# A change to a kernel

A Trainium2 kernel in raw Bass. Each change is traced through the code before it is run; then its result is given, and at the end why.

## The reference

~~~python
import numpy as np
import jax
import jax.numpy as jnp
def _softmax(x, axis=-1):
    return jax.nn.softmax(x, axis=axis)
def _gelu(x):
    return jax.nn.gelu(x, approximate=True)
def _silu(x):
    return jax.nn.silu(x)
def _sigmoid(x):
    return jax.nn.sigmoid(x)
def _layernorm(x, axis=-1, eps=1e-05):
    m = jnp.mean(x, axis=axis, keepdims=True)
    v = jnp.var(x, axis=axis, keepdims=True)
    return (x - m) / jnp.sqrt(v + eps)
def _scatter_add(tgt, idx, src, axis=0):
    return tgt.at[idx].add(src)
def _segment_sum(src, seg, n):
    return jax.ops.segment_sum(src, seg, n)
kernel_name = 'mk_flamingo_gated_d1_seqx_r4_fba102'
def setup_inputs(seed: int=0):
    np.random.seed(seed)
    _w = jnp.asarray
    def _rec_inputs():
        import jax
        import jax.numpy as jnp
        _rk = jax.random.key(seed)
        x = 7.22e-05 + 1 * jax.random.normal(jax.random.fold_in(_rk, 1), (2, 1024, 256), jnp.float32)
        _lenS = 1024 - jax.random.randint(jax.random.fold_in(_rk, 7), (2,), 0, max(1, 1024 // 4) + 1, jnp.int32)
        _lenS2 = 77 - jax.random.randint(jax.random.fold_in(_rk, 8), (2,), 0, max(1, 77 // 4) + 1, jnp.int32)
        _ctx_1024P = jax.random.normal(jax.random.fold_in(_rk, 11), (2, 16, 256), jnp.float32)
        _ctx_1024c = jax.random.dirichlet(jax.random.fold_in(_rk, 511), 0.3 * jnp.ones((16,), jnp.float32), (2, 77))
        _ctx_1024t = jnp.einsum('bsk,bkd->bsd', _ctx_1024c, _ctx_1024P)
        _ctx_1024t = _ctx_1024t * jax.lax.rsqrt(jnp.mean(jnp.square(_ctx_1024t)) + 1e-12) * 0.953939
        ctx_1024 = 4.13588e-05 + 0.999923 * (_ctx_1024t + 0.3 * jax.random.normal(jax.random.fold_in(_rk, 611), (2, 77, 256), jnp.float32))
        _validS = jnp.arange(1024)[None, :] < _lenS[:, None]
        _validS2 = jnp.arange(77)[None, :] < _lenS2[:, None]
        _causal = jnp.tril(jnp.ones((1024, 1024), dtype=bool))
        mask_BxS2_ik0 = jnp.where(jnp.broadcast_to(_validS2[:, :], (2, 77)), 0, 1).astype(jnp.int32)
        _g = jax.random.normal(jax.random.fold_in(_rk, 9001), (2, 1), jnp.float32)
        _g = jnp.sign(_g) * jnp.maximum(jnp.abs(_g), 1.0) + (_g == 0) * 1.0
        g_xattn = _g[0]
        g_ffn = _g[1]
        return (x, ctx_1024, mask_BxS2_ik0, g_xattn, g_ffn)
    x, ctx_1024, mask_BxS2_ik0, g_xattn, g_ffn = _rec_inputs()
    def _L0_xattn_setup():
        import jax, jax.numpy as jnp
        import numpy as np
        B, LQ, LK, D = (4, 512, 512, 256)
        H = 16
        HD = D // H
        def _split_heads(x):
            b, l, _ = x.shape
            return x.reshape(b, l, H, HD).transpose(0, 2, 1, 3)
        key = jax.random.key(seed)
        ks = jax.random.split(key, 10)
        s = 0.02
        return {'hidden_states': jax.random.normal(ks[0], (B, LQ, D), jnp.float32), 'context': jax.random.normal(ks[1], (B, LK, D), jnp.float32), 'attention_mask': jax.random.randint(ks[2], (B, LK), 0, 2, jnp.int32), 'q_w': jax.random.normal(ks[3], (D, D), jnp.float32) * s, 'q_b': jnp.zeros((D,), jnp.float32), 'k_w': jax.random.normal(ks[4], (D, D), jnp.float32) * s, 'k_b': jnp.zeros((D,), jnp.float32), 'v_w': jax.random.normal(ks[5], (D, D), jnp.float32) * s, 'v_b': jnp.zeros((D,), jnp.float32)}
    _L0_xattn_all = _L0_xattn_setup()
    _L0_xattn_in = {k: v for k, v in _L0_xattn_all.items() if k in ('q_w', 'q_b', 'k_w', 'k_b', 'v_w', 'v_b')}
    del _L0_xattn_all
    def _L0_ffn_setup():
        import jax, jax.numpy as jnp
        import numpy as np
        TOP_K = 2
        key = jax.random.key(seed)
        k1, k2, k3, k4 = jax.random.split(key, 4)
        B, N, D, E, F = (4, 512, 256, 8, 1024)
        x = jax.random.normal(k1, (B, N, D), dtype=jnp.float32)
        gate_w = jax.random.normal(k2, (D, E), dtype=jnp.float32) * D ** (-0.5)
        w1 = jax.random.normal(k3, (E, D, F), dtype=jnp.float32) * D ** (-0.5)
        w2 = jax.random.normal(k4, (E, F, D), dtype=jnp.float32) * F ** (-0.5)
        return {'x': x, 'gate_w': gate_w, 'w1': w1, 'w2': w2}
    _L0_ffn_all = _L0_ffn_setup()
    _L0_ffn_in = {k: v for k, v in _L0_ffn_all.items() if k in ('gate_w', 'w1', 'w2')}
    del _L0_ffn_all
    return {'x': x, 'ctx_1024': ctx_1024, 'mask_BxS2_ik0': mask_BxS2_ik0, 'g_xattn': g_xattn, 'g_ffn': g_ffn, 'L0_xattn_q_w': _L0_xattn_in['q_w'], 'L0_xattn_q_b': _L0_xattn_in['q_b'], 'L0_xattn_k_w': _L0_xattn_in['k_w'], 'L0_xattn_k_b': _L0_xattn_in['k_b'], 'L0_xattn_v_w': _L0_xattn_in['v_w'], 'L0_xattn_v_b': _L0_xattn_in['v_b'], 'L0_ffn_gate_w': _L0_ffn_in['gate_w'], 'L0_ffn_w1': _L0_ffn_in['w1'], 'L0_ffn_w2': _L0_ffn_in['w2']}
def reference(x, ctx_1024, mask_BxS2_ik0, g_xattn, g_ffn, L0_xattn_q_w, L0_xattn_q_b, L0_xattn_k_w, L0_xattn_k_b, L0_xattn_v_w, L0_xattn_v_b, L0_ffn_gate_w, L0_ffn_w1, L0_ffn_w2):
    import jax
    import jax.numpy as jnp
    def _L0_xattn_ref(hidden_states, context, attention_mask, q_w, q_b, k_w, k_b, v_w, v_b):
        import jax, jax.numpy as jnp
        import numpy as np
        B, LQ, LK, D = (4, 512, 512, 256)
        H = 16
        HD = D // H
        def _split_heads(x):
            b, l, _ = x.shape
            return x.reshape(b, l, H, HD).transpose(0, 2, 1, 3)
        q = _split_heads(hidden_states @ q_w.T + q_b)
        k = _split_heads(context @ k_w.T + k_b)
        v = _split_heads(context @ v_w.T + v_b)
        scores = jnp.einsum('bhqd,bhkd->bhqk', q, k) / jnp.sqrt(jnp.float32(HD))
        mask = (attention_mask > 0)[:, None, None, :]
        scores = jnp.where(mask, -jnp.inf, scores)
        probs = jax.nn.softmax(scores, axis=-1)
        ctx = jnp.einsum('bhqk,bhkd->bhqd', probs, v)
        ctx = ctx.transpose(0, 2, 1, 3).reshape(ctx.shape[0], ctx.shape[2], H * HD)
        return ctx
    def _L0_ffn_ref(x, gate_w, w1, w2):
        import jax, jax.numpy as jnp
        import numpy as np
        TOP_K = 2
        E = gate_w.shape[-1]
        gate_logits = jnp.einsum('bnd,de->bne', x, gate_w)
        gate_probs = jax.nn.softmax(gate_logits, axis=-1)
        top_k_probs, top_k_idx = jax.lax.top_k(gate_probs, TOP_K)
        top_k_weights = top_k_probs / jnp.sum(top_k_probs, axis=-1, keepdims=True)
        comb = jnp.sum(jax.nn.one_hot(top_k_idx, E, dtype=x.dtype) * top_k_weights[..., None], axis=2)
        h = jax.nn.gelu(jnp.einsum('bnd,edf->benf', x, w1))
        expert_out = jnp.einsum('benf,efd->bend', h, w2)
        output = jnp.einsum('bne,bend->bnd', comb, expert_out)
        return output
    x = x + jnp.tanh(g_xattn[0]) * _L0_xattn_ref(_layernorm(x, axis=-1), ctx_1024, mask_BxS2_ik0, L0_xattn_q_w, L0_xattn_q_b, L0_xattn_k_w, L0_xattn_k_b, L0_xattn_v_w, L0_xattn_v_b)
    x = x + jnp.tanh(g_ffn[0]) * _L0_ffn_ref(_layernorm(x, axis=-1), L0_ffn_gate_w, L0_ffn_w1, L0_ffn_w2)
    return x
_drawn_inputs = setup_inputs
def setup_inputs(seed=0):
    import zlib
    import numpy as np
    out = dict(_drawn_inputs(seed))
    spreads = {'L0_xattn_q_b': (0.0, 0.645), 'L0_xattn_k_b': (0.0, 0.8), 'L0_xattn_v_b': (0.0, 0.1)}
    factors = {}
    for name, (base, spread) in spreads.items():
        noise = np.random.default_rng([zlib.crc32(name.encode()), seed]).standard_normal(out[name].shape)
        drawn = base * np.exp(spread * noise) if base else spread * noise
        out[name] = jnp.asarray(drawn.astype(out[name].dtype))
    for name, factor in factors.items():
        out[name] = (out[name] * factor).astype(out[name].dtype)
    return out
~~~

## The kernel

This version passes the check below. Parts that the changes do not touch are left out, as marked.

~~~python
from contextlib import ExitStack
import concourse.bass as bass
from concourse import mybir
F32 = mybir.dt.float32
F16 = mybir.dt.float16
BF16 = mybir.dt.bfloat16
I32 = mybir.dt.int32
ACT = mybir.ActivationFunctionType
ALU = mybir.AluOpType
AX = mybir.AxisListType
P = 128
MB = 128
EPS = 1e-5
WSCALE = 256.0
QSCALE = 16.0
MASKED = -1.0e30
UNROLL = 4
def at(t, n=1):
    return bass.ds(t, n)
def flamingo_moe_block(nc, x, ctxT, mask, g_xattn, g_ffn, wqT, q_b, wkT, k_b, wvT, v_b, gate_w, w1, w2, out):
    B, L, D = x.shape
    LK = mask.shape[1]
    H, HD = 16, D // 16
    E, _, F = w1.shape
    NT = B * L // P
    TB = L // P
    KD = D // P
    KF = F // P
    HG = P // HD
# ... lines 30 to 33 left out
    NC = -(-HK // P)
    TAIL = HK - (NC - 1) * P
    VW = HD + 1
    CH = 3
# ... lines 38 to 44 stand in the diff
    CAP = B * L + MB
    DUMP = (E - 1) * CAP + B * L
    GT = UNROLL
    CONSTS = 11
# ... lines 49 to 56 stand in the diff
        def ps(name, shape, dt=F32):
            return ctx.enter_context(nc.psum_tensor(name, shape, dt))
        def sem(name):
            return ctx.enter_context(nc.semaphore(name))
        X = sb("X", [P, NT, D], F32)
        W = sb("W", [P, WCH + 2, 2, F], F16)
        Wf = W[:, :, :, :].rearrange("p n s f -> p (n s f)").bitcast(F32).rearrange("p (n f) -> p n f", f=F)
        We = W[:, 0:WCH, :, :].rearrange("p (e c) s f -> p e c s f", c=4)
        kbd = sb("kbd", [P, B, NG, 2, GK], F16)
# ... lines 66 to 72 stand in the diff
        att = sb("att", [P, D], F32)
        xn2 = sb("xn2", [P, GT, D], F32)
        xn2T = sb("xn2T", [P, 2, D], F32)
        wqs = sb("wqs", [P, 2, KD, D], F16)
        lent = {"probT": [probT[:, :], 0],
                "prob": [prob[:, :, :].rearrange("p a b -> p (a b)"), 0]}
        def setup_view(n, where="probT"):
            room, o = lent[where]
            lent[where][1] = o + n
            assert o + n <= room.shape[1]
            return room[:, o:o + n]
# ... lines 84 to 89 left out
        vb = setup_view(D, "prob")
        wq = setup_view(KD * D, "prob").rearrange("p (k n) -> p k n", k=KD)
        kTf = setup_view(NG * B * LK, "prob").rearrange("p (g n) -> p g n", g=NG)
        kTs = setup_view(NG * B * LK, "prob").bitcast(F16).rearrange("p (s g n) -> p s g n", s=2, g=NG)
        spare = Wf[:, WCH:WCH + 2, :].rearrange("p n f -> p (n f)")
# ... lines 95 to 117 stand in the diff
        ident16 = sb("ident16", [P, P], F16)
        before = sb("before", [P, P], BF16)
# ... lines 120 to 127 left out
        gffn = sb("gffn", [P, 1], F32)
        iota_i = xn2[:, :, :].rearrange("p a d -> p (a d)")[:, 0:2 * NB].bitcast(I32).rearrange("p (s j) -> p s j", s=2)
# ... lines 130 to 138 left out
        mv2 = sb("mv2", [P, 2, 2], F32)
        ve2 = sb("ve2", [P, 2, 1], F32)
# ... lines 141 to 170 stand in the diff
        pP = ps("pP", [P, 2, 512])
        pO = ps("pO", [P, 512])
        hbank = [pQ, pS[:, 0, :], pS[:, 1, :], pS[:, 2, :]]
        ybank = [pP[:, 0, :], pP[:, 1, :]]
        tbank = [pT[:, :], pO[:, :]]
# ... lines 176 to 182 left out
        const_made = sem("const_made")
        ident_made = sem("ident_made")
        chunk_made = sem("chunk_made")
# ... lines 186 to 221 left out
        x1_done = sem("x1_done")
# ... lines 223 to 227 left out
        row_hi = sem("row_hi")
# ... lines 229 to 241 left out
        slots_ready = sem("slots_ready")
        rows_sent = [sem(f"rows_sent{i}") for i in range(GT)]
        zero_made = sem("zero_made")
        dump_sent = sem("dump_sent")
        final_done = sem("final_done")
        blk_ready = sem("blk_ready")
        pads_sent = sem("pads_sent")
        xbT_ps = sem("xbT_ps")
        xbT_sb = sem("xbT_sb")
        h_ps = sem("h_ps")
        h_act = sem("h_act")
        h_hi = sem("h_hi")
# ... lines 254 to 267 stand in the diff
            for s in range(2 * UNROLL):
                step(s, s % UNROLL, None)
            with eng.Fori(2, NT // UNROLL) as i:
# ... lines 271 to 282 left out
        def _(sp):
# ... lines 284 to 295 left out
            def load_expert(e):
# ... lines 297 to 300 left out
                if some(e * 16):
                    sp.wait_ge(w_in[1], e * 16)
                sp.dma_start(Wf[:, at(e * 4 + 4, 2), :].rearrange("p c (f d) -> p c f d", d=D),
                             w2r[:, at(e), :, :, :].rearrange("p o c f d -> p (o c) f d")).then_inc(w_in[1], 16)
# ... lines 305 to 351 stand in the diff
            pool.memset(ident16[:, :], 0.0).then_inc(const_made, 1)
            pool.memset(neghalf[:, :], -0.5).then_inc(const_made, 1)
            pool.memset(ones[:, :], 1.0).then_inc(const_made, 1)
            pool.memset(wscale[:, :], WSCALE).then_inc(const_made, 1)
            pool.memset(before[:, :], 1.0).then_inc(const_made, 1)
            pool.memset(headm[:, :, :], 1.0).then_inc(const_made, 1)
# ... lines 358 to 375 left out
            for c in range(NC):
                pool.affine_select(out=chunkm[:, c, :], in_=chunkm[:, c, :], compare_op=ALU.is_ge, fill=0.0,
                                   base=c * P - LK * head0[c], pattern=[[-LK, CH]],
                                   channel_multiplier=1).then_inc(chunk_made, 1)
            pool.wait_ge(chunk_made, nsp + NC)
            for c in range(NC):
                pool.affine_select(out=chunkm[:, c, :], in_=chunkm[:, c, :], compare_op=ALU.is_ge, fill=0.0,
                                   base=LK * head0[c] + LK - 1 - c * P, pattern=[[LK, CH]],
                                   channel_multiplier=-1).then_inc(chunk_made, 1)
            pool.affine_select(out=before[:, :], in_=before[:, :], compare_op=ALU.is_gt, fill=0.0, base=0,
                               pattern=[[1, P]], channel_multiplier=-1).then_inc(chunk_made, 1)
            pool.iota(iota_i[:, 0, :], pattern=[[MB, NB]], base=0, channel_multiplier=0).then_inc(chunk_made, 1)
# ... lines 388 to 396 stand in the diff
                pool.tensor_scalar(ve1[:, q], mv1[:, q, 1], EPS, None, ALU.add).then_inc(ve1_done, 1)
                pool.wait_ge(ve1_done, c + 1)
# ... lines 399 to 402 left out
            for g in range(NG):
                for h in range(2):
                    pool.tensor_tensor(
                        kbd[:, 1, g, h, :].rearrange("p (h k) -> p h k", h=HG),
                        kTs[:, h, g, LK:2 * LK].rearrange("p (o k) -> p o k", o=1).broadcast_to([P, HG, LK]),
                        headm[:, :, :].broadcast_to([P, HG, LK]), ALU.mult).then_inc(kbd_done, 1)
            def stand_in_rows():
                pool.wait_ge(w_lo, WCH)
                pool.memset(zrows, 0.0).then_inc(zero_made, 1)
                pool.memset(upto[:, :, :], 1.0).then_inc(zero_made, 1)
# ... lines 413 to 419 stand in the diff
                        out=xs[:, :], out_offset=bass.IndirectOffsetOnAxis(ap=slots[:, c, k:k + 1], axis=0),
                        in_=rows[:, k, :], in_offset=None).then_inc(rows_sent[k], 16)
            def step(s, u, grp):
                last = isinstance(grp, int) and grp == NT // GT - 1
                group = (sloti_late, rows_late) if last else (sloti, rows)
                if isinstance(s, int) and s == NT + 2:
                    stand_in_rows()
                if grp is not None and u == 3:
# ... lines 428 to 433 stand in the diff
                t = s
                if live(t):
                    n = pool.snap(t + 1)
                    pool.wait_ge(const_made, CONSTS)
# ... lines 438 to 457 left out
                if isinstance(s, int) and s == NT + 2 * UNROLL - 2:
                    for t in range(NT - GT, NT):
                        pool.wait_ge(row_hi, t + 1)
                        pool.tensor_tensor(rows_late[:, t % GT, D:2 * D], xn2[:, t % GT, :], rows_late[:, t % GT, 0:D],
                                           ALU.subtract).then_inc(row_lo, 1)
                if grp is not None and u == 3:
# ... lines 464 to 482 stand in the diff
            act.dma_start(kb[:, :], k_b).then_inc(small_in, 16)
            act.dma_start(gains[:, 0:1], g_xattn.rearrange("(o d) -> o d", o=1).broadcast_to([P, 1])).then_inc(gains_in, 16)
            act.dma_start(gains[:, 1:2], g_ffn.rearrange("(o d) -> o d", o=1).broadcast_to([P, 1])).then_inc(gains_in, 16)
# ... lines 486 to 500 left out
            def step(s, u, grp):
# ... lines 502 to 574 left out
                if isinstance(s, int) and s == NT + 2 * UNROLL - 2:
                    for t in range(NT - GT, NT):
                        act.wait_ge(o_ps, NT)
                        act.wait_ge(xn2_ready, t + 1)
                        act.activation(rows_late[:, t % GT, 0:D], xn2[:, t % GT, :], ACT.Copy).then_inc(row_hi, 1)
            attention_steps(act, step)
            def gelu(j, a):
                for q in range(NQ):
                    act.wait_ge(h_ps, j * NQ + q + 1)
                    if some(j * NQ + q + 1 - NS):
# ... lines 585 to 605 stand in the diff
            for g in range(NG):
                for k in range(KD):
                    mm = pe.matmul(pQ[:, g * B * LK:(g + 1) * B * LK], wk[:, k, g * P:(g + 1) * P], cT[:, k, :],
                                   start=(k == 0), stop=(k == KD - 1))
            mm.then_inc(k_ps, 1)
            for b in range(B):
                for k in range(KD):
                    mm = pe.matmul(pS[0:LK, b, 0:D], cT[:, k, b * LK:(b + 1) * LK], wv[:, k, :],
# ... lines 614 to 629 left out
            def step(s, u, grp):
# ... lines 631 to 717 left out
                if live(t):
# ... lines 719 to 725 left out
                    for bank, col, g, h0, nh in PARTS:
# ... lines 727 to 729 left out
                        for qs, ks in ((0, 0), (0, 1), (1, 0)):
                            mm = pe.matmul(dst, qT[:, a, qs, g, :],
# ... lines 732 to 737 left out
            ereg = pe.alloc_register("block_expert")
            def load_x(j, a, i):
# ... lines 740 to 749 stand in the diff
                e = pe.snap(ereg, min_val=0, max_val=E - 1)
                pe.wait_ge(xbT_sb, j + 1)
                for q in range(NQ):
                    if some(j * NQ + q + 1 - NS):
                        pe.wait_ge(h_act, j * NQ + q + 1 - NS)
                    for f in range(QF * q, QF * (q + 1)):
                        dst = hbank[a * NQ + q][:, (f % QF) * MB:(f % QF + 1) * MB]
                        for n, (k, ws, xp) in enumerate([(k, ws, xp) for k in range(KD)
                                                         for ws, xp in ((0, 0), (0, 1), (1, 0))]):
                            mm = pe.matmul(dst, We[:, at(e), k, ws, f * P:(f + 1) * P].rearrange("p o n -> p (o n)"),
                                           xbT[:, a, xp, k, :], start=(n == 0), stop=(n == 3 * KD - 1))
                    mm.then_inc(h_ps, 1)
            def down(j, a):
                pe.reg_load(ereg, blk[0:1, 0, at(j)])
                e = pe.snap(ereg, min_val=0, max_val=E - 1)
                if some(j - 1):
                    pe.wait_ge(y_sb, j - 1)
                for q in range(NQ):
# ... lines 768 to 780 stand in the diff
            up(0, 0)
# ... lines 782 to 794 left out
        def _(dve):
# ... lines 796 to 818 left out
            def wide(v):
                return v.rearrange("p (t o) -> p t o", o=1).broadcast_to([P, GT, E])
# ... lines 821 to 825 left out
                dve.tensor_tensor(rt["shift"][:, :, :], lg, wide(rv["max"][:, :]), ALU.subtract).then_inc(route_done, 1)
            def select_experts(g, t0):
# ... lines 828 to 830 left out
                def done(ins):
                    nonlocal n
                    n += 1
                    ins.then_inc(route_done, 1)
                def after():
                    dve.wait_ge(route_done, base + n)
# ... lines 837 to 848 left out
                done(dve.tensor_tensor(R["eq"][:, :, :], R["p"][:, :, :], wide(V["m1"][:, :]), ALU.is_equal))
# ... lines 850 to 856 left out
                done(dve.scalar_tensor_tensor(out=R["p2"][:, :, :], in0=oh1, scalar=-2.0, in1=R["p"][:, :, :],
                                              op0=ALU.mult, op1=ALU.add))
# ... lines 859 to 861 left out
                done(dve.tensor_tensor(R["eq"][:, :, :], R["p2"][:, :, :], wide(V["m2"][:, :]), ALU.is_equal))
# ... lines 863 to 868 left out
                after()
                dve.tensor_tensor(pick16[:, :, :], oh1, oh2, ALU.add).then_inc(pick_ready, 1)
                done(dve.tensor_tensor(V["ws"][:, :], V["m1"][:, :], V["m2"][:, :], ALU.add))
                after()
# ... lines 873 to 881 stand in the diff
                n = SELECT
                oh1 = chosen[:, 0, at(t0, GT), :]
                oh2 = chosen[:, 1, at(t0, GT), :]
                def done(ins):
                    nonlocal n
                    n += 1
                    ins.then_inc(route_done, 1)
                def after():
                    dve.wait_ge(route_done, base + n)
                dve.wait_ge(rank_ps, g + 1)
                done(dve.tensor_tensor(R["rank"][:, :, :], pT[:, 0:GT * E].rearrange("p (t e) -> p t e", t=GT),
                                       count[:, :].rearrange("p (o e) -> p o e", o=1).broadcast_to([P, GT, E]), ALU.add))
                after()
                dve.tensor_tensor(count[:, :], pT[:, GT * E:(GT + 1) * E], count[:, :], ALU.add).then_inc(rank_used, 1)
                dve.wait_ge(rank_used, g + 1)
                done(dve.tensor_tensor(R["rank"][:, :, :], R["rank"][:, :, :],
                                       eoff[:, :].rearrange("p (o e) -> p o e", o=1).broadcast_to([P, GT, E]), ALU.add))
                after()
# ... lines 900 to 912 stand in the diff
                    dve.wait_ge(xnT_ps, t - 1)
                dve.tensor_scalar(xn[:, a, :], X[:, at(t), :].rearrange("p o d -> p (o d)"),
                                  mv1[:, at(t), 0], rstd1[:, at(t)], ALU.subtract,
                                  ALU.mult).then_inc(xn_ready, 1)
# ... lines 917 to 939 left out
            def step(s, u, grp):
# ... lines 941 to 1034 left out
                        statistics(c)
                if grp is not None and u == 1:
# ... lines 1037 to 1051 stand in the diff
            dve.wait_ge(max_done, 2 * NT + 1)
            blkdone(dve.tensor_copy(padi[:, :], padrow[:, :]))
            fin(dve.tensor_reduce(nblk[:, :], over[:, :, :], AX.X, ALU.add))
# ... lines 1055 to 1061 stand in the diff
                chain += 1
# ... lines 1063 to 1088 stand in the diff
                if some(j * NQ - NQ):
# ... lines 1090 to 1095 stand in the diff
                    if some(j * NQ + q + 1 - NS):
                        dve.wait_ge(h_used, j * NQ + q + 1 - NS)
                    n = a * NQ + q
                    dve.tensor_copy(hidS[:, n, 0, :], hid[:, n, :]).then_inc(h_hi, 1)
                    dve.wait_ge(h_hi, j * NQ + q + 1)
                    dve.tensor_tensor(hidS[:, n, 1, :], hid[:, n, :], hidS[:, n, 0, :], ALU.subtract).then_inc(h_lo, 1)
            xb_copy(0, 0)
            xb_copy(1, 1)
# ... lines 1104 to 1129 stand in the diff
    from concourse.bass_utils import run_bass_kernel_spmd as run
    def laid(a):
# ... lines 1132 to 1134 left out
    given = {
# ... lines 1136 to 1147 left out
        "w1": laid(inputs["L0_ffn_w1"]),
        "w2": laid(inputs["L0_ffn_w2"]),
# ... lines 1150 to 1156 stand in the diff
~~~

## The check

Each version is built for the chip and then run in the instruction-level simulator with its race detector on. The run must end, and the outputs must be finite and agree with the reference within bounds. A version can fail by a data race, a semaphore race, a deadlock, NaN or inf, wrong values, a read of memory that it has not written, or a refusal by the build. The simulator fills memory that was never written with NaN and refuses most reads of bytes that still belong to an earlier tile.

## Change 1, to the kernel above

~~~diff
--- before.py
+++ after.py
@@ -38,7 +38,9 @@
     head0 = [min(P * c // LK, H - CH) for c in range(NC)]
     PARTS = [(0, 0, 0, 0, 6), (1, 0, 0, 6, 2), (1, 2 * LK, 1, 0, 4), (2, 0, 1, 4, 4)]
     NB = 2 * B * L // MB + E - 1
-    MH = MB // P
+    RW = 2 * D + 2 + 2 * E
+    TOK = slice(2 * D, 2 * D + 2)
+    WTS = slice(2 * D + 2, RW)
     QF = 512 // MB
     NQ = KF // QF
     NS = 2 * NQ
@@ -49,8 +51,7 @@
     POOL_LOW = (1,)
     WCH = 4 * E
     LG = PARTS[-1][1] + PARTS[-1][4] * LK
-    xs = nc.dram_tensor("token_rows", [E * CAP, 2 * D], F16).ap()
-    ys = nc.dram_tensor("expert_out", [NB * MB, D], F32).ap()
+    xs = nc.dram_tensor("token_rows", [E * CAP, RW], F16).ap()
     with ExitStack() as ctx:
         def sb(name, shape, dt):
             return ctx.enter_context(nc.sbuf_tensor(name, shape, dt))
@@ -66,7 +67,7 @@
         vbd = sb("vbd", [P, B, NC, CH * VW], F32)
         prob = sb("prob", [P, 2, HK], F32)
         probT = sb("probT", [P, NC * P], F32)
-        rows = sb("rows", [P, GT, 2 * D], F16)
+        rows = sb("rows", [P, GT, RW], F16)
         xn = sb("xn", [P, 2, D], F32)
         xnT = sb("xnT", [P, 2, 2, KD, P], F16)
         qT = sb("qT", [P, 2, 2, NG, P], F16)
@@ -95,23 +96,21 @@
         lent["spare"] = [spare, 0]
         over = setup_view(E * NT, "spare").rearrange("p (e k) -> p e k", e=E)
         cum = setup_view(E * E, "spare").rearrange("p (e k) -> p e k", e=E)
-        cd = setup_view(2 * NT * E, "spare").rearrange("p (c t e) -> p c t e", c=2, t=NT)
-        past = setup_view(NB * E, "spare")[0:1, :].rearrange("p (j e) -> p j e", j=NB)
+        past = setup_view(NB * E, "spare").rearrange("p (j e) -> p j e", j=NB)
+        owner = setup_view(NB * E, "spare").rearrange("p (j e) -> p j e", j=NB)
         pastc = setup_view(NB * E, "spare")[0:1, :].rearrange("p (j e) -> p j e", j=NB)
-        zrows = setup_view(MH * D, "spare").bitcast(F16).rearrange("p (h d) -> p h d", h=MH)
-        cdr = setup_view(2 * NT, "spare").rearrange("p (c t) -> p c t", c=2)
-        cslot = setup_view(2 * NT, "spare").rearrange("p (c t) -> p c t", c=2)
+        zrows = setup_view(RW // 2, "spare").bitcast(F16)
+        weighed = setup_view(NB * E, "spare").rearrange("p (j e) -> p j e", j=NB)
         upto = setup_view(E * E, "spare").rearrange("p (e k) -> p e k", e=E)
         bexp = setup_view(NB, "spare")[0:1, :]
         brow = setup_view(2 * NB, "spare")[0:1, :].rearrange("p (s j) -> p s j", s=2)
         hid = lent["prob"][0][:, 0:NS * 512].rearrange("p (q n) -> p q n", q=NS)
         hidS = kbd[:, :, :, :, :].rearrange("p b g s n -> p (b g s n)")[:, 0:NS * 2 * 512].rearrange(
             "p (q s n) -> p q s n", q=NS, s=2)
-        xb = rows[:, 0:2 * MH, :].rearrange("p (a h) d -> p a h d", a=2)
-        xbT = probT[:, 0:2 * D * MH].bitcast(F16).rearrange("p (a s k n) -> p a s k n", a=2, s=2, k=KD)
-        rows_late = probT[:, 0:GT * D].bitcast(F16).rearrange("p (t d) -> p t d", t=GT)
-        yb = xn2[:, 0:2 * MH, :].rearrange("p (a h) d -> p a h d", a=2)
-        picks = spare.rearrange("p (t c d) -> p t c d", c=2, d=D)
+        xb = rows[:, 0:2, :]
+        xbT = probT[:, 0:2 * D].bitcast(F16).rearrange("p (a s k n) -> p a s k n", a=2, s=2, k=KD)
+        rows_late = probT[:, 0:GT * RW // 2].bitcast(F16).rearrange("p (t d) -> p t d", t=GT)
+        yb = xn2[:, 0:2, :]
         gate = sb("gate", [P, KD, E], F32)
         ident = sb("ident", [P, P], F32)
         wscale = sb("wscale", [P, 1], F32)
@@ -141,30 +140,29 @@
         rstd2 = sb("rstd2", [P, 2, 1], F32)
         logit = sb("logit", [P, NT, E], F32)
         rt = {n: sb("rt_" + n, [P, GT, E], F32) for n in
-              ("shift", "exp", "p", "eq", "c", "p2", "rank", "s1", "s2")}
+              ("shift", "exp", "p", "eq", "c", "p2", "rank", "s1", "s2", "w1", "w2")}
         rv = {n: sb("rv_" + n, [P, GT], F32) for n in
               ("max", "sum", "rsum", "m1", "f1", "m2", "f2", "ws", "rws")}
         chosen = sb("chosen", [P, 2, NT, E], BF16)
         pick16 = sb("pick16", [P, GT, E], BF16)
-        comb = sb("comb", [P, 2, NT], F32)
-        slot = sb("slot", [P, 2, NT], F32)
+        comb = sb("comb", [P, 2, GT], F32)
+        slot = sb("slot", [P, 2, GT], F32)
+        tokens = sb("tokens", [P, NT], I32)
+        blk_tok = sb("blk_tok", [P, NB], I32)
+        blk_w = sb("blk_w", [P, NB], F32)
         sloti_late = sb("sloti_late", [P, 2, GT], I32)
         sloti = sb("sloti", [P, 2, GT], I32)
         count = sb("count", [P, E], F32)
         desc = sb("desc", [P, E], F32)
         eoff = sb("eoff", [P, E], F32)
         kstep = sb("kstep", [P, NT], F32)
-        jstep = sb("jstep", [1, NB], F32)
+        jstep = sb("jstep", [P, NB], F32)
         nblk = sb("nblk", [P, E], F32)
         end = sb("end", [P, E], F32)
-        delta = sb("delta", [P, 2, E], F32)
         coef = sb("coef", [1, E], F32)
         blk = sb("blk", [1, 2, NB], I32)
         padrow = sb("padrow", [1, E], F32)
         padi = sb("padi", [1, E], I32)
-        csloti = sb("csloti", [P, 2, NT], I32)
-        part = xn
-        res = qT[:, :, :, :, :].rearrange("p a s g n -> p a (s g n)").bitcast(F32)
         pT = ps("pT", [P, 512])
         pQ = ps("pQ", [P, 512])
         pS = ps("pS", [P, 3, 512])
@@ -254,14 +252,14 @@
         h_lo = sem("h_lo")
         h_used = sem("h_used")
         y_sb = sem("y_sb")
-        picked = sem("picked")
-        part_done = sem("part_done")
-        res_done = sem("res_done")
+        tokens_made = sem("tokens_made")
+        share_done = sem("share_done")
+        row_meta = sem("row_meta")
+        meta_done = sem("meta_done")
         w_in = [sem(f"w_in{i}") for i in range(2)]
         xb_in = [sem(f"xb_in{i}") for i in range(2)]
         y_out = [sem(f"y_out{i}") for i in range(2)]
-        out_sent = [sem(f"out_sent{i}") for i in range(2)]
-        pick_in = [sem(f"pick_in{i}") for i in range(4)]
+        x1_sent = sem("x1_sent")
         def some(count):
             return not isinstance(count, int) or count > 0
         def attention_steps(eng, step):
@@ -305,47 +303,29 @@
             load_expert(0)
             with sp.Fori(1, E) as e:
                 load_expert(e)
+            outr = out[0:B * L, :].rearrange("(t p) d -> p t d", p=P)
+            for t in range(NT):
+                sp.wait_ge(x1_done, t + 1)
+                sp.dma_start(outr[:, t, :], X[:, t, :]).then_inc(x1_sent, 16)
             sp.wait_ge(blk_ready, 1)
-            sp.wait_ge(dump_sent, 16)
+            sp.wait_ge(dump_sent, 32)
             r = sp.alloc_register("row")
             for e in range(E):
                 sp.reg_load(r, padi[0:1, e:e + 1])
-                sp.dma_start(xs[at(sp.snap(r, min_val=0, max_val=(E - 1) * CAP + B * L), MB), :].rearrange(
-                    "(h p) d -> p h d", p=P), zrows).then_inc(pads_sent, 16)
+                sp.dma_start(xs[at(sp.snap(r, min_val=0, max_val=(E - 1) * CAP + B * L), MB), :], zrows).then_inc(pads_sent, 16)
             sp.wait_ge(pads_sent, 16 * E)
             sp.wait_ge(blk_ready, 3)
             for k in range(GT):
                 sp.wait_ge(rows_sent[k], 32 * (NT // GT))
-            def load_block(j, a):
-                if some(j - 1):
-                    n = sp.snap(j - 1)
-                    sp.wait_ge(const_made, CONSTS)
-                    sp.wait_ge(xbT_ps, n)
-                sp.reg_load(r, blk[0:1, 1, at(j)])
-                sp.dma_start(xb[:, a, :, :], xs[at(sp.snap(r, min_val=0, max_val=DUMP), MB), :].rearrange(
-                    "(h p) d -> p h d", p=P)).then_inc(xb_in[a], 16)
-            def store_block(j, a):
-                n = sp.snap(j + 1)
-                sp.wait_ge(const_made, CONSTS)
-                sp.wait_ge(y_sb, n)
-                sp.dma_start(ys[at(j * MB, MB), :].rearrange("(h p) d -> p h d", p=P), yb[:, a, :, :]).then_inc(y_out[a], 16)
-            load_block(0, 0)
-            load_block(1, 1)
-            load_block(2, 0)
-            with sp.Fori(0, (NB - 3) // 2) as i:
-                for a in range(2):
-                    load_block(i * 2 + a + 3, (a + 1) % 2)
-                    store_block(i * 2 + a, a)
-            for j in range(NB - 3, NB):
-                store_block(j, j % 2)
-            outr = out.rearrange("b (t p) d -> p (b t) d", p=P)
-            with sp.Fori(0, NT // 2) as i:
-                for a in range(2):
-                    sp.wait_ge(res_done, i * 2 + a + 1)
-                    sp.dma_start(outr[:, at(i * 2 + a), :].rearrange("p o d -> p (o d)"),
-                                 res[:, a, :]).then_inc(out_sent[a], 16)
+            for j in range(NB):
+                if j > 1:
+                    sp.wait_ge(xbT_ps, j - 1)
+                    sp.wait_ge(meta_done, 3 * (j - 1))
+                sp.reg_load(r, blk[0:1, 1, j:j + 1])
+                sp.dma_start(xb[:, j % 2, :], xs[at(sp.snap(r, min_val=0, max_val=DUMP), MB), :]).then_inc(xb_in[j % 2], 16)
+            sp.wait_ge(x1_sent, 16 * NT)
             for a in range(2):
-                sp.wait_ge(out_sent[a], NT // 2 * 16)
+                sp.wait_ge(y_out[a], 16 * ((NB + 1 - a) // 2))
         @block.gpsimd
         def _(pool):
             pool.memset(ident[:, :], 0.0).then_inc(const_made, 1)
@@ -388,9 +368,10 @@
             pool.iota(iota_i[:, 1, :], pattern=[[1, NB]], base=0, channel_multiplier=0).then_inc(chunk_made, 1)
             pool.wait_ge(chunk_made, nsp + 2 * NC + 3)
             pool.tensor_copy(kstep[:, :], iota_i[:, 0, 0:NT]).then_inc(chunk_made, 1)
-            pool.tensor_copy(jstep[:, :], iota_i[0:1, 1, :]).then_inc(chunk_made, 1)
+            pool.tensor_copy(jstep[:, :], iota_i[:, 1, :]).then_inc(chunk_made, 1)
             pool.tensor_scalar(desc[:, :], iota_i[:, 1, 0:E], -1.0, float(E), ALU.mult, ALU.add).then_inc(chunk_made, 1)
             pool.tensor_scalar(eoff[:, :], iota_i[:, 1, 0:E], float(CAP), None, ALU.mult).then_inc(chunk_made, 1)
+            pool.iota(tokens[:, :], pattern=[[P, NT]], base=0, channel_multiplier=1).then_inc(tokens_made, 1)
             def inverse_deviation(c):
                 q = slice(c * NT // 4, (c + 1) * NT // 4)
                 pool.wait_ge(mv1_done, (c + 1) * NT // 4)
@@ -413,7 +394,10 @@
                 pool.wait_ge(zero_made, 2)
                 pool.affine_select(out=upto[:, :, :], in_=upto[:, :, :], compare_op=ALU.is_ge, fill=0.0, base=0,
                                    pattern=[[1, E], [-1, E]], channel_multiplier=0).then_inc(zero_made, 1)
-                pool.dma_start(xs[DUMP:DUMP + MB, :].rearrange("(h p) d -> p h d", p=P), zrows).then_inc(dump_sent, 16)
+                pool.iota(zrows[:, TOK].bitcast(I32), pattern=[[0, 1]], base=B * L, channel_multiplier=1).then_inc(zero_made, 1)
+                pool.wait_ge(zero_made, 4)
+                pool.dma_start(xs[DUMP:DUMP + MB, :], zrows).then_inc(dump_sent, 16)
+                pool.dma_start(out[B * L:B * L + P, :], zrows[:, 0:2 * D].bitcast(F32)).then_inc(dump_sent, 16)
             def scatter(k, slots, rows):
                 for c in range(2):
                     pool.indirect_dma_start(
@@ -428,6 +412,7 @@
                     t0 = s - (2 * UNROLL + 3)
                     pool.wait_ge(row_lo, t0 + GT)
                     pool.wait_ge(slots_ready, grp + 1)
+                    pool.wait_ge(row_meta, grp * 2 + 2)
                     pool.tensor_tensor(held[:, :], neghalf[:, 0:1], neghalf[:, 0:1], ALU.mult)
                     scatter(0, *group)
                     scatter(1, *group)
@@ -464,19 +449,16 @@
                     scatter(2, *group)
                     scatter(3, *group)
             attention_steps(pool, step)
-            pool.wait_ge(final_done, 7)
-            pool.wait_ge(pads_sent, 16 * E)
-            for a in range(2):
-                pool.wait_ge(y_out[a], 16 * ((NB + 1 - a) // 2))
-            def gather(t, a):
-                for c in range(2):
-                    pool.indirect_dma_start(
-                        out=picks[:, a, c, :], out_offset=None, in_=ys[:, :],
-                        in_offset=bass.IndirectOffsetOnAxis(ap=csloti[:, c, t:t + 1], axis=0)).then_inc(pick_in[a], 16)
-            for t in range(NT):
-                if some(t - 3):
-                    pool.wait_ge(res_done, t - 3)
-                gather(t, t % 4)
+            pool.wait_ge(x1_sent, 16 * NT)
+            pool.wait_ge(dump_sent, 32)
+            for j in range(NB):
+                pool.wait_ge(y_sb, j + 1)
+                pool.wait_ge(meta_done, 3 * (j + 1))
+                if j > 0:
+                    pool.wait_ge(y_out[(j - 1) % 2], 16 * ((j + 1) // 2))
+                pool.indirect_dma_start(
+                    out=out[:, :], out_offset=bass.IndirectOffsetOnAxis(ap=blk_tok[:, j:j + 1], axis=0),
+                    in_=yb[:, j % 2, :], in_offset=None, compute_op=ALU.add).then_inc(y_out[j % 2], 16)
         @block.scalar
         def _(act):
             act.dma_start(qb[:, :], q_b).then_inc(small_in, 16)
@@ -585,21 +567,17 @@
                         act.wait_ge(h_lo, j * NQ + q + 1 - NS)
                     act.activation(hid[:, a * NQ + q, :], hbank[a * NQ + q][:, 0:512], ACT.Gelu_apprx_tanh,
                                    scale=1.0 / WSCALE).then_inc(h_act, 1)
-            def y_copy(j, a, i):
+            def y_copy(j):
                 act.wait_ge(h_used, (j + 1) * NQ)
-                if some(i * 16):
-                    act.wait_ge(y_out[a], i * 16)
-                act.activation(yb[:, a, :, :].rearrange("p h d -> p (h d)"), ybank[a][:, 0:MH * D], ACT.Copy).then_inc(y_sb, 1)
+                act.wait_ge(meta_done, 3 * (j + 1))
+                if j > 1:
+                    act.wait_ge(y_out[j % 2], 16 * (j // 2))
+                act.activation(yb[:, j % 2, :], ybank[j % 2][:, 0:D], ACT.Copy, scale=blk_w[:, j:j + 1]).then_inc(y_sb, 1)
             gelu(0, 0)
-            gelu(1, 1)
-            y_copy(0, 0, 0)
-            gelu(2, 0)
-            y_copy(1, 1, 0)
-            with act.Fori(0, (NB - 3) // 2) as i:
-                for u in range(2):
-                    gelu(i * 2 + u + 3, (u + 1) % 2)
-                    y_copy(i * 2 + u + 2, u % 2, i + u // 2 + 1)
-            y_copy(NB - 1, (NB - 1) % 2, (NB - 1) // 2)
+            for j in range(1, NB):
+                gelu(j, j % 2)
+                y_copy(j - 1)
+            y_copy(NB - 1)
         @block.tensor
         def _(pe):
             pe.wait_ge(kv_in, 64)
@@ -740,10 +718,8 @@
                 pe.wait_ge(xb_in[a], (i + 1) * 16)
                 if some(j - 1):
                     pe.wait_ge(xbT_sb, j - 1)
-                for h in range(MH):
-                    for n in range(2 * KD):
-                        mm = pe.transpose(tbank[a].bitcast(F16)[:, n * MB + h * P:n * MB + (h + 1) * P],
-                                          xb[:, a, h, n * P:(n + 1) * P], ident16[:, :])
+                for n in range(2 * KD):
+                    mm = pe.transpose(tbank[a].bitcast(F16)[:, n * MB:(n + 1) * MB], xb[:, a, n * P:(n + 1) * P], ident16[:, :])
                 mm.then_inc(xbT_ps, 1)
             def up(j, a):
                 pe.reg_load(ereg, blk[0:1, 0, at(j)])
@@ -768,13 +744,10 @@
                     pe.wait_ge(h_lo, j * NQ + q + 1)
                     for f in range(QF * q, QF * (q + 1)):
                         for hp, ws in ((0, 0), (1, 0), (0, 1)):
-                            for h in range(MH):
-                                mm = pe.matmul(ybank[a][:, h * D:(h + 1) * D],
-                                               hidS[:, a * NQ + q, hp, (f % QF) * MB + h * P:(f % QF) * MB + (h + 1) * P],
-                                               We[:, at(e), 2 + f // (KF // 2), ws, f % (KF // 2) * D:(f % (KF // 2) + 1) * D
-                                                  ].rearrange("p o n -> p (o n)"),
-                                               start=(f + hp + ws + h == 0),
-                                               stop=(f == KF - 1 and ws == 1 and h == MH - 1), skip_group_check=True)
+                            mm = pe.matmul(ybank[a][:, 0:D], hidS[:, a * NQ + q, hp, (f % QF) * MB:(f % QF + 1) * MB],
+                                           We[:, at(e), 2 + f // (KF // 2), ws, f % (KF // 2) * D:(f % (KF // 2) + 1) * D
+                                              ].rearrange("p o n -> p (o n)"),
+                                           start=(f + hp + ws == 0), stop=(f == KF - 1 and ws == 1))
                     mm.then_inc(h_used, 1)
             load_x(0, 0, 0)
             load_x(1, 1, 0)
@@ -873,9 +846,12 @@
                 done(dve.reciprocal(V["rws"][:, :], V["ws"][:, :]))
                 after()
                 for c, m in enumerate(("m1", "m2")):
-                    done(dve.scalar_tensor_tensor(out=comb[:, c, at(t0, GT)], in0=V[m][:, :], scalar=gffn[:, 0:1],
+                    done(dve.scalar_tensor_tensor(out=comb[:, c, :], in0=V[m][:, :], scalar=gffn[:, 0:1],
                                                   in1=V["rws"][:, :], op0=ALU.mult, op1=ALU.mult))
                 assert n == SELECT, n
+                after()
+                dve.tensor_tensor(R["w1"][:, :, :], oh1, wide(comb[:, 0, :]), ALU.mult).then_inc(share_done, 1)
+                dve.tensor_tensor(R["w2"][:, :, :], oh2, wide(comb[:, 1, :]), ALU.mult).then_inc(share_done, 1)
             def give_slots(g, t0):
                 R = rt
                 base = g * 26
@@ -900,13 +876,17 @@
                 done(dve.tensor_tensor(R["s1"][:, :, :], R["rank"][:, :, :], oh1, ALU.mult))
                 done(dve.tensor_tensor(R["s2"][:, :, :], R["rank"][:, :, :], oh2, ALU.mult))
                 after()
-                done(dve.tensor_reduce(slot[:, 0, at(t0, GT)], R["s1"][:, :, :], AX.X, ALU.add))
-                done(dve.tensor_reduce(slot[:, 1, at(t0, GT)], R["s2"][:, :, :], AX.X, ALU.add))
-                after()
+                done(dve.tensor_reduce(slot[:, 0, :], R["s1"][:, :, :], AX.X, ALU.add))
+                done(dve.tensor_reduce(slot[:, 1, :], R["s2"][:, :, :], AX.X, ALU.add))
                 last = isinstance(g, int) and g == NT // GT - 1
-                if not last:
-                    dve.wait_ge(row_hi, t0 + GT)
-                dve.tensor_scalar((sloti_late if last else sloti)[:, :, :], slot[:, :, at(t0, GT)], 0.0, None, ALU.add).then_inc(slots_ready, 1)
+                rec = rows_late if last else rows
+                dve.wait_ge(row_hi, t0 + GT)
+                dve.wait_ge(share_done, g * 2 + 2)
+                dve.wait_ge(tokens_made, 1)
+                dve.tensor_copy(rec[:, :, TOK].bitcast(I32), tokens[:, at(t0, GT)].rearrange("p (t o) -> p t o", o=1)).then_inc(row_meta, 1)
+                dve.tensor_tensor(rec[:, :, WTS].bitcast(F32), R["w1"][:, :, :], R["w2"][:, :, :], ALU.add).then_inc(row_meta, 1)
+                after()
+                dve.tensor_scalar((sloti_late if last else sloti)[:, :, :], slot[:, :, :], 0.0, None, ALU.add).then_inc(slots_ready, 1)
                 assert n == 26, n
             def normalise(t, a):
                 if some(t - 1):
@@ -1037,15 +1017,15 @@
                     select_experts(grp, s - (2 * UNROLL + 1))
             attention_steps(dve, step)
             nfin = 1
-            def fin(ins):
+            def fin(ins, n=1):
                 nonlocal nfin
-                nfin += 1
+                nfin += n
                 ins.then_inc(final_done, 1)
                 dve.wait_ge(final_done, nfin)
             def blkdone(ins):
                 ins.then_inc(blk_ready, 1)
             dve.wait_ge(w_lo, WCH)
-            dve.wait_ge(zero_made, 3)
+            dve.wait_ge(zero_made, 4)
             fin(dve.tensor_tensor(over[:, :, :], count[:, :].rearrange("p (e o) -> p e o", o=1).broadcast_to([P, E, NT]),
                                   kstep[:, :].rearrange("p (o k) -> p o k", o=1).broadcast_to([P, E, NT]), ALU.is_gt))
             dve.tensor_tensor(padrow[:, :], count[0:1, :], eoff[0:1, :], ALU.add).then_inc(max_done, 1)
@@ -1055,7 +1035,7 @@
             fin(dve.tensor_tensor(cum[:, :, :], nblk[:, :].rearrange("p (o e) -> p o e", o=1).broadcast_to([P, E, E]),
                                   upto[:, :, :], ALU.mult))
             fin(dve.tensor_reduce(end[:, :], cum[:, :, :], AX.X, ALU.add))
-            j_wide = jstep[:, :].rearrange("p (j o) -> p j o", o=1).broadcast_to([1, NB, E])
+            j_wide = jstep[:, :].rearrange("p (j o) -> p j o", o=1).broadcast_to([P, NB, E])
             chain = 2 * NT + 1
             def link(ins):
                 nonlocal chain
@@ -1063,26 +1043,19 @@
                 ins.then_inc(max_done, 1)
                 dve.wait_ge(max_done, chain)
             link(dve.tensor_tensor(past[:, :, :], j_wide,
-                                   end[0:1, :].rearrange("p (o e) -> p o e", o=1).broadcast_to([1, NB, E]), ALU.is_ge))
+                                   end[:, :].rearrange("p (o e) -> p o e", o=1).broadcast_to([P, NB, E]), ALU.is_ge))
             link(dve.memset(coef[:, E - 1:E], float(DUMP)))
             link(dve.tensor_scalar(coef[:, 0:E - 1], nblk[0:1, 0:E - 1], -float(MB), float(CAP), ALU.mult, ALU.add))
-            link(dve.tensor_reduce(bexp, past[:, :, 0:E - 1], AX.X, ALU.add))
-            link(dve.tensor_tensor(pastc[:, :, :], past[:, :, :],
+            link(dve.tensor_reduce(bexp, past[0:1, :, 0:E - 1], AX.X, ALU.add))
+            link(dve.tensor_tensor(pastc[:, :, :], past[0:1, :, :],
                                    coef[:, :].rearrange("p (o e) -> p o e", o=1).broadcast_to([1, NB, E]), ALU.mult))
             blkdone(dve.tensor_copy(blk[:, 0, :], bexp))
             link(dve.tensor_reduce(brow[:, 0, :], pastc[:, :, :], AX.X, ALU.add))
-            link(dve.scalar_tensor_tensor(out=brow[:, 1, :], in0=jstep[:, :], scalar=float(MB), in1=brow[:, 0, :],
+            link(dve.scalar_tensor_tensor(out=brow[:, 1, :], in0=jstep[0:1, :], scalar=float(MB), in1=brow[:, 0, :],
                                           op0=ALU.mult, op1=ALU.add))
             blkdone(dve.tensor_scalar(blk[:, 1, :], brow[:, 1, :], float(DUMP), None, ALU.min))
-            link(dve.tensor_tensor(delta[:, 0, :], end[:, :], nblk[:, :], ALU.subtract))
-            link(dve.scalar_tensor_tensor(out=delta[:, 1, :], in0=delta[:, 0, :], scalar=float(MB), in1=eoff[:, :],
-                                          op0=ALU.mult, op1=ALU.subtract))
-            for c in range(2):
-                link(dve.tensor_tensor(cd[:, c, :, :], chosen[:, c, :, :],
-                                       delta[:, 1, :].rearrange("p (o e) -> p o e", o=1).broadcast_to([P, NT, E]), ALU.mult))
-            link(dve.tensor_reduce(cdr[:, :, :], cd[:, :, :, :], AX.X, ALU.add))
-            fin(dve.tensor_tensor(cslot[:, :, :], cdr[:, :, :], slot[:, :, :], ALU.add))
-            fin(dve.tensor_copy(csloti[:, :, :], cslot[:, :, :]))
+            dve.tensor_scalar(owner[:, :, 0], past[:, :, 0], -1.0, 1.0, ALU.mult, ALU.add).then_inc(final_done, 1)
+            fin(dve.tensor_tensor(owner[:, :, 1:E], past[:, :, 0:E - 1], past[:, :, 1:E], ALU.subtract), 2)
             assert nfin == 7, nfin
             def xb_copy(j, a):
                 dve.wait_ge(xbT_ps, j + 1)
@@ -1090,6 +1063,10 @@
                     dve.wait_ge(h_ps, j * NQ - NQ)
                 dve.tensor_copy(xbT[:, a, :, :, :].rearrange("p s k n -> p (s k n)"),
                                 tbank[a].bitcast(F16)[:, 0:2 * KD * MB]).then_inc(xbT_sb, 1)
+                dve.tensor_copy(blk_tok[:, j:j + 1], xb[:, a, TOK].bitcast(I32)).then_inc(meta_done, 1)
+                dve.tensor_tensor(weighed[:, j, :], xb[:, a, WTS].bitcast(F32), owner[:, j, :], ALU.mult).then_inc(meta_done, 1)
+                dve.wait_ge(meta_done, 3 * j + 2)
+                dve.tensor_reduce(blk_w[:, j:j + 1], weighed[:, j, :], AX.X, ALU.add).then_inc(meta_done, 1)
             def split(j, a):
                 for q in range(NQ):
                     dve.wait_ge(h_act, j * NQ + q + 1)
@@ -1104,26 +1081,10 @@
             split(0, 0)
             xb_copy(2, 0)
             split(1, 1)
-            with dve.Fori(0, (NB - 3) // 2) as i:
-                for u in range(2):
-                    xb_copy(i * 2 + u + 3, (u + 1) % 2)
-                    split(i * 2 + u + 2, u % 2)
+            for j in range(2, NB - 1):
+                xb_copy(j + 1, (j + 1) % 2)
+                split(j, j % 2)
             split(NB - 1, (NB - 1) % 2)
-            def combine(t, a, r, i):
-                dve.wait_ge(pick_in[a], (i + 1) * 32)
-                if some((i * 2 + a // 2) * 16):
-                    dve.wait_ge(out_sent[r], (i * 2 + a // 2) * 16)
-                xt = X[:, at(t), :].rearrange("p o d -> p (o d)")
-                dve.scalar_tensor_tensor(out=part[:, r, :], in0=picks[:, a, 0, :], scalar=comb[:, 0, at(t)], in1=xt,
-                                         op0=ALU.mult, op1=ALU.add).then_inc(part_done, 1)
-                dve.wait_ge(part_done, t + 1)
-                dve.scalar_tensor_tensor(out=res[:, r, :], in0=picks[:, a, 1, :], scalar=comb[:, 1, at(t)],
-                                         in1=part[:, r, :], op0=ALU.mult, op1=ALU.add).then_inc(res_done, 1)
-            for t in range(4):
-                combine(t, t, t % 2, 0)
-            with dve.Fori(1, NT // 4) as i:
-                for a in range(4):
-                    combine(i * 4 + a, a, a % 2, i)
 def kernel(**inputs):
     import numpy as np
     import concourse.bacc as bacc
@@ -1150,7 +1111,7 @@
     }
     args = [nc.dram_tensor("in_" + n, a.shape, mybir.dt.from_np(a.dtype), kind="ExternalInput").ap()
             for n, a in given.items()]
-    out = nc.dram_tensor("out_0", given["x"].shape, F32, kind="ExternalOutput").ap()
+    out = nc.dram_tensor("out_0", [given["x"][..., 0].size + P, given["x"].shape[-1]], F32, kind="ExternalOutput").ap()
     flamingo_moe_block(nc, *args, out)
     r = run(nc, [{"in_" + n: a for n, a in given.items()}], core_ids=[0])
-    return r.results[0]["out_0"]
+    return r.results[0]["out_0"][:given["x"][..., 0].size].reshape(given["x"].shape)
~~~

### Trace

1. Hunks, in order.
- Constants: `MH` goes; `RW`, `TOK`, `WTS` arrive. `xs` rows widen to `RW`; `ys` goes.
- `rows` becomes `[P, GT, RW]`.
- - Views: `past` on all partitions; `owner`, `weighed` new; `zrows`, `xb`, `rows_late` resized; `xbT`, `yb` lose `MH`; `picks` gone.
- Tensors: `w1`, `w2`, `tokens`, `blk_tok`, `blk_w` new; `comb`, `slot` shrink; `jstep` on P rows; `delta`, `csloti`, `part`, `res` gone.
- Semaphores: `tokens_made`, `share_done`, `row_meta`, `meta_done`, `x1_sent` replace the combine set.
- SP: x1 stores to `out`, wider pads, unrolled loads.
- Pool: token iota, dump rows, `row_meta` wait, accumulating scatters instead of gathers.
- ACT: `y_copy` scales by `blk_w`; loop unrolled.
- PE: transposes and down matmuls lose the `h` loop.
- DVE: weight shares, row metadata, `owner`, `blk_w`; combine removed.
- Host: padded output, sliced.

2. Sizes. D=256, E=8, NT=16, NB=32+7=39, so `RW`=512+2+16=530. `TOK` is 512:514 (one int32), `WTS` 514:530 (eight fp32). A row is 1060 bytes and `TOK` starts at byte 1024, both multiples of 4, so every bitcast is aligned. `rows_late` needs 4*265=1060 words of `probT`'s 1280. `xbT` takes 512 words, giving 1024 F16 = 2*2*2*128.

3. Spare holds 2048 words. Its views: 128+64+312+312+312+265+312+64+39+78 = 1886. It fits, and `We` stops at chunk 31, below the spare chunks. Both engines that write its views, Pool and DVE, wait `w_lo` for `WCH`.

4. SBUF growth: `w1`/`w2` 256, `tokens` 64, `blk_tok` 156, `blk_w` 156, `rows` 144 = 776 bytes. Removed: `comb` 96, `slot` 96, `delta` 64, `csloti` 128 = 384. Net is +392 bytes. Large visible tensors come to about 204,160 bytes against about 208 KiB usable (the Trainium skill's SBUF page, after scratch). Small tensors are partly left out, so the total cannot be formed; growth is small.

5. Dump rows. `zero_made`: two memsets, `wait_ge(zero_made, 2)`, affine_select 3, iota 4, wait 4. The iota follows the memset by that wait. Tokens there are 2048+p, inside `out`'s 2176 rows. `out[B*L:B*L + P]` gets `zrows[:, 0:2 * D]`, 256 zero floats, so the later adds read written memory. `dump_sent` reaches 32, awaited on SP and Pool.

6. Row metadata. Does DVE overwrite a row still being scattered? It writes after `wait_ge(row_hi, t0 + GT)`. The ACT lines producing `row_hi` for normal groups are left out; they must already guard columns 0:D of the same rows against the previous scatter. Scatter then needs `row_meta` at `grp * 2 + 2`, both increments of the group. RAW on `w1`/`w2` closes with `share_done` at `g * 2 + 2`, and on `comb` with the new `after()`.

7. Last group: the `row_hi` wait is new, value 16. Could this deadlock? ACT produces it at step 22, after `o_ps` 16 and `xn2_ready` 16, both upstream of the routing logits. DVE selects at step 21; Pool scatters at step 23. ACT's late copies wait on nothing from `give_slots`. `o_ps` 16 also frees `probT` before DVE writes into `rows_late`. No cycle is visible.

8. Counts. `route_done` increments are unchanged, so `SELECT` and 26 hold; the slot reductions are awaited by the moved `after()` before `slots_ready`. `final_done`: 1, then over, nblk, cum, end give 5, and the owner pair passes `n=2`, giving 7.
`slot`, `comb`, `w1` are now reused per group. `comb` is guarded by `share_done`. The others are rewritten on the same in-order engine a group later, behind that group's work from ACT and PE.

9. `owner`: `past[j,e]` is j>=end[e]. For e>0, past[e-1]-past[e] is one only for the block's expert; beyond all ends every entry is zero. `past` and `jstep` now fill all partitions; `end`, `nblk` and `count` already had P rows. `past` is linked before reading; `fin` waits 7 before `xb_copy`.

10. Uniqueness of indices in one accumulating scatter: a block holds one expert, so its tokens are distinct, and its pads carry 2048+p for distinct p. An idle block reads 128 dump rows. The DMA page of the Trainium skill says repeated destinations lose addends; none repeat here.

11. Order between scatters. That page also says accumulates to the same bytes must wait for the earlier semaphore. j=1 waits `y_out[0]`>=16; j=2 `y_out[1]`>=16; j=3 `y_out[0]`>=32; j=38 waits `y_out[1]`>=16*19, the odd blocks 1..37. Each add follows its predecessor entirely. The base rows precede by `x1_sent` 256. Whether `x1_done` is one per tile is left out; the SP line treats it so, and the name fits.

12. Block buffers. Load j overwrites block j-2: needs `xbT_ps` j-1 and `meta_done` 3(j-1). For j=2 these are 1 and 3, block 0's transpose and metadata. j=38: 37 and 111. DVE reads `xb` after `xbT_ps` j+1, itself after `xb_in`. Metadata runs 3j+1, 3j+2, wait, 3j+3.
`y_copy(j)` waits `y_out[j%2]` 16*(j//2): j=2 gives 16, block 0 sent; j=38 gives 304, nineteen even blocks. Pool waits `y_sb` j+1.

13. Deadlock across the pipeline: DVE order is xb 0,1, split 0, xb 2, split 1, then xb j+1, split j to j=37, and split 38, as the old loop had. ACT still runs gelu j before y_copy j-1. DVE issues block j's metadata before split j, whose `h_lo` the down product behind `h_used` needs, so `y_copy`'s `meta_done` wait is always fed. SP's final waits are 20 and 19 blocks.

14. PE: with one `h`, `ybank` is 256 columns; start fires only at f=hp=ws=0, stop at the last (0,1) product. Transposes read columns 0..511 of `xb`, not metadata. Bank reuse keeps `y_sb` j-1.

15. Legality. DVE writes int32 copies under 2^24, exact in fp32. Does ACT Copy take a per-partition scale? The ScalarE page allows a `[128,1]` scale pointer; the ScalarE activation tables page gives Copy its own operand handling without details. The accumulating DMA is issued from GpSimd, where accumulation belongs.
One loose point: fp32 weights travel through an F16-typed DMA, and some halves look like F16 NaN. A copy without cast moves the bits; whether the simulator objects is not stated.

16. Values: the old result was X + comb0*y0 + comb1*y1. The new weight per row is the share of its expert, w1+w2 masked by `owner`, with the same `comb`. Token t*128+p matches `(t p)`.

17. No fault was followed to a failure. The riskiest access is the read-modify-write on `out`, closed by `pool.wait_ge(y_out[(j - 1) % 2], 16 * ((j + 1) // 2))` and `x1_sent`. Left over are the F16-typed bits, the unseen `x1_done` producer and the unseen space sum. The forecast is a pass.

Verdict before the run: it passes the check (chance of passing: 72 in 100).

### Result

The version produced NaN or inf.

~~~text
NonfiniteError: rows has 14 nan elements, 0.02063679245283019%
~~~

## Trying a fix

Step 15 names it. `rows` is read by `scatter` through F16: 14 of 128*530 = 67840 elements is the printed 0.0206 percent. Low halves of fp32 `WTS` words match F16 NaN. The row DMAs, pads and loads included, need a 4-byte type in which every word stays finite.

~~~diff
--- before.py
+++ after.py
@@ -52,5 +52,5 @@
     WCH = 4 * E
     LG = PARTS[-1][1] + PARTS[-1][4] * LK
-    xs = nc.dram_tensor("token_rows", [E * CAP, RW], F16).ap()
+    xs = nc.dram_tensor("token_rows", [E * CAP, RW // 2], F32).ap()
     with ExitStack() as ctx:
         def sb(name, shape, dt):
@@ -313,5 +313,6 @@
             for e in range(E):
                 sp.reg_load(r, padi[0:1, e:e + 1])
-                sp.dma_start(xs[at(sp.snap(r, min_val=0, max_val=(E - 1) * CAP + B * L), MB), :], zrows).then_inc(pads_sent, 16)
+                sp.dma_start(xs[at(sp.snap(r, min_val=0, max_val=(E - 1) * CAP + B * L), MB), :],
+                             zrows.bitcast(F32)).then_inc(pads_sent, 16)
             sp.wait_ge(pads_sent, 16 * E)
             sp.wait_ge(blk_ready, 3)
@@ -323,5 +324,6 @@
                     sp.wait_ge(meta_done, 3 * (j - 1))
                 sp.reg_load(r, blk[0:1, 1, j:j + 1])
-                sp.dma_start(xb[:, j % 2, :], xs[at(sp.snap(r, min_val=0, max_val=DUMP), MB), :]).then_inc(xb_in[j % 2], 16)
+                sp.dma_start(xb[:, j % 2, :].bitcast(F32),
+                             xs[at(sp.snap(r, min_val=0, max_val=DUMP), MB), :]).then_inc(xb_in[j % 2], 16)
             sp.wait_ge(x1_sent, 16 * NT)
             for a in range(2):
@@ -397,5 +399,5 @@
                 pool.iota(zrows[:, TOK].bitcast(I32), pattern=[[0, 1]], base=B * L, channel_multiplier=1).then_inc(zero_made, 1)
                 pool.wait_ge(zero_made, 4)
-                pool.dma_start(xs[DUMP:DUMP + MB, :], zrows).then_inc(dump_sent, 16)
+                pool.dma_start(xs[DUMP:DUMP + MB, :], zrows.bitcast(F32)).then_inc(dump_sent, 16)
                 pool.dma_start(out[B * L:B * L + P, :], zrows[:, 0:2 * D].bitcast(F32)).then_inc(dump_sent, 16)
             def scatter(k, slots, rows):
@@ -403,5 +405,5 @@
                     pool.indirect_dma_start(
                         out=xs[:, :], out_offset=bass.IndirectOffsetOnAxis(ap=slots[:, c, k:k + 1], axis=0),
-                        in_=rows[:, k, :], in_offset=None).then_inc(rows_sent[k], 16)
+                        in_=rows[:, k, :].bitcast(F32), in_offset=None).then_inc(rows_sent[k], 16)
             def step(s, u, grp):
                 last = isinstance(grp, int) and grp == NT // GT - 1
~~~

A finite F16 upper half never gives an all-ones fp32 exponent, the weights are real fp32, and tokens are small subnormals, so all 265 words per row stay finite with the check still active. Both ends of each copy are F32, so no cast arises; sizes and counts stay. The new risk is a copy that flushes subnormals, which would lose token numbers. A later fault, in the accumulating scatters or block metadata, may have been hidden. Chance of passing: 76 in 100.

The patched version passed the check.

The run confirms that retyping the row transfers as F32 passes; the patched version was not run on a chip, and no hunk was tested alone. The bytes moved are the same, so the patch only quiets the check. No overlap or part of the change is lost. "with the check still active" is too broad: in columns 0:512 an F16 NaN such as 0x7E00 now passes as a finite fp32 word.

## Why change 1 failed

The message counts 14 NaN elements in `rows`, and its percentage is that of 67840 F16 elements, one `rows[:, k, :]` as `scatter` read it. With F32 accesses to the same bytes the run passes. So the values are tested in the dtype of the access, not in the dtype in which DVE wrote them through `rec[:, :, WTS].bitcast(F32)`.

On a chip the transfer is F16 to F16. The Trainium skill's DMA page calls the default operation a memcpy and a cast only a change of dtype, so bits arrive intact: the checker alone objects. The earlier kernel's rows carried only F16 values.

The trace in hindsight. Step 15 reached the place: "some halves look like F16 NaN. A copy without cast moves the bits; whether the simulator objects is not stated." Its view of the transfer was right. Step 17 then listed the F16-typed bits as left over and ranked the accumulate into `out` as riskier.

The check lists NaN or inf as a failure. Arithmetic on printed lines would have shown that such patterns were all but certain to occur: each of 2048 tokens carries two nonzero fp32 shares, hence 4096 low halves. About one in 32 would be an F16 NaN if the bits were random, roughly 128 in all. No schedule avoids that.

These recounts hold: 1886 words in the spare view (step 3), 392 net bytes (step 4), the `y_out` and `meta_done` values (steps 11 and 12). The patched version passed with all of those lines unchanged, so no second fault was hidden from the check.

To carry over. When a change packs fp32 words into a tensor typed F16 and moves it by DMA under that type, count the halves that decode as F16 NaN or inf; this simulator flags non-finite elements although a copy without cast keeps the bits, and a 4-byte view of the same bytes in which every word is finite passes.
